# A change to a kernel

A Trainium2 kernel in Tile for eight cores. Each change is traced through the code before it is run; then its result is given, and at the end why.

## The inputs

From the reference program:

~~~python
kernel_name = 'mk_flamingo_gated_d1_seqx_r4_421739'
~~~

The reference program's inputs, by name, type and shape, before any split over the cores:

~~~text
x: bfloat16 [2, 1024, 256]
ctx_1024: bfloat16 [2, 77, 256]
fside_BxS2_0: bfloat16 [2, 77]
g_xattn: bfloat16 [1]
g_ffn: bfloat16 [1]
L0_xattn_Wq: bfloat16 [256, 1024]
L0_xattn_Wk: bfloat16 [256, 1024]
L0_xattn_Wv: bfloat16 [256, 1024]
L0_xattn_Wo: bfloat16 [1024, 256]
L0_ffn_wr: bfloat16 [256, 8]
L0_ffn_br: bfloat16 [8]
L0_ffn_w1: bfloat16 [8, 256, 1024]
L0_ffn_b1: bfloat16 [8, 1024]
L0_ffn_w2: bfloat16 [8, 1024, 256]
L0_ffn_b2: bfloat16 [8, 256]
~~~

## The kernel

This version passes the check below.

~~~python
from contextlib import ExitStack
import concourse.bass as bass
from concourse import mybir
from concourse.libnrt import CoreAddress, get_dma_mask_from_physical
from concourse.masks import make_identity
from concourse.replica_groups import logical_to_physical_core_id
F32 = mybir.dt.float32
BF = mybir.dt.bfloat16
I32 = mybir.dt.int32
F16 = mybir.dt.float16
U32 = mybir.dt.uint32
ALU = mybir.AluOpType
ACT = mybir.ActivationFunctionType
AX = mybir.AxisListType
EPS = 1e-5
def input_shard_spec():
    return {
        "x": ("core_a", ("core_b", "hbm"), None),
        "ctx_1024": ("core_a", None, None),
        "fside_BxS2_0": ("core_a", None),
        "L0_xattn_Wv": (None, ("core_b", "hbm")),
    }
def kernel(tc, ins, outs):
    nc = tc.nc
    x = ins["x"][0]
    ctx = ins["ctx_1024"][0]
    S = 77
    with tc.sbuf_pool(name="sb", bufs=1) as sb, tc.psum_pool(name="ps", bufs=8) as ps, tc.manual_schedule():
        uid = [0]
        def T(shape, dt, name):
            return sb.tile(shape, dt, name=name)
        zz = T([128, 256], BF, "zz")
        def PB(dt=F32, warm=0):
            uid[0] += 1
            p = ps.tile([128, 512 if dt == F32 else 1024], dt, name=f"ps{uid[0]}", tag="ps")
            o = p[:].bitcast(F32) if dt == BF else p[:]
            for _ in range(warm):
                nc.tensor.matmul(o[:, 0:256], lhsT=zz[:, 0:128], rhs=zz[:], start=True, stop=True)
            return p
        def fill(n):
            PB(F32, n)
        xb = T([128, 2, 256], BF, "xb")
        cb = T([S, 256], BF, "cb")
        Wq = T([128, 2, 1024], BF, "Wq")
        Wk = T([128, 2, 1024], BF, "Wk")
        Wv = T([128, 2, 256], BF, "Wv")
        Wo = T([128, 8, 256], BF, "Wo")
        W1 = T([128, 8, 2, 1024], BF, "W1")
        W2K = [(0, 6), (6, 7), (7, 8)]
        W2 = [T([128, 8, k1 - k0, 256], BF, f"W2{k0}") for k0, k1 in W2K]
        wr = T([128, 2, 8], BF, "wr")
        br = T([128, 8], F32, "br")
        row = T([1, 96], BF, "row")
        b1 = T([8, 1024], BF, "b1")
        b2 = T([8, 256], BF, "b2")
        wkv = ins["L0_xattn_Wk"].rearrange("(k p) f -> p k f", p=128)
        wqv = ins["L0_xattn_Wq"].rearrange("(k p) f -> p k f", p=128)
        nc.sync.dma_start(out=xb[:], in_=x.rearrange("(t p) f -> p t f", p=128))
        nc.scalar.dma_start(out=Wk[:, :, 0:512], in_=wkv[:, :, 0:512])
        nc.sync.dma_start(out=cb[:], in_=ctx)
        nc.scalar.dma_start(out=Wq[:, :, 0:512], in_=wqv[:, :, 0:512])
        nc.sync.dma_start(out=Wk[:, :, 512:1024], in_=wkv[:, :, 512:1024])
        nc.sync.dma_start(out=Wq[:, :, 512:1024], in_=wqv[:, :, 512:1024])
        nc.scalar.preload_act_table(ACT.Exp)
        nc.sync.dma_start(out=row[:, 16:16 + S], in_=ins["fside_BxS2_0"][:, :])
        nc.sync.dma_start(out=Wv[:], in_=ins["L0_xattn_Wv"].rearrange("(k p) f -> p k f", p=128))
        nc.sync.dma_start(out=Wo[:], in_=ins["L0_xattn_Wo"].rearrange("(j p) f -> p j f", p=128))
        small = [
            [(wr[:], ins["L0_ffn_wr"].rearrange("(p k) e -> p k e", k=2))],
            [(row[:, 0:1], ins["g_xattn"][None, :]), (row[:, 1:2], ins["g_ffn"][None, :])],
            [(row[:, 2:10], ins["L0_ffn_br"][None, :])],
            [(b1[:], ins["L0_ffn_b1"][:, :])],
            [(b2[:], ins["L0_ffn_b2"][:, :])],
        ]
        def load_w1(e, hold=None, k0=0, k1=2):
            if hold:
                hold(out=W1[0:1, e, k0, 0:2], in_=zz[0:1, 0:2])
            nc.sync.dma_start(out=W1[:, e, k0:k1], in_=ins["L0_ffn_w1"][e].rearrange("(k p) f -> p k f", p=128)[:, k0:k1])
            for dst, src in small[e] if k1 == 2 and e < len(small) else []:
                nc.sync.dma_start(out=dst, in_=src)
        w2v = ins["L0_ffn_w2"].rearrange("e (k p) h -> p e k h", p=128)
        def load_w2():
            for e in range(8):
                nc.sync.dma_start(out=W2[0][:, e], in_=w2v[:, e, 0:6])
            for k, e0, e1 in ((6, 0, 4), (7, 0, 4), (6, 4, 8), (7, 4, 6), (7, 6, 8)):
                nc.sync.dma_start(out=W2[k - 5][:, e0:e1, 0], in_=w2v[:, e0:e1, k])
        pieces = [(i, h) for i in range(2) for h in range(2)]
        every = [T([64, 7, 256], BF, f"every{i}{h}") for i, h in pieces]
        nc.vector.memset(zz[:], 0.0)
        ident = T([128, 128], BF, "ident")
        make_identity(nc, ident[:])
        mhalf = T([128, 2], F32, "mhalf")
        nc.vector.memset(mhalf[:], -0.5)
        nmx = [T([128, 128], BF, f"nmx{i}") for i in range(2)]
        for t in nmx:
            nc.vector.memset(t[:], 0.0)
        vm = T([S, 4, 65], BF, "vm")
        nc.vector.memset(vm[:, :, 64:65], 1.0)
        vall = T([S, 4, 4, 65], BF, "vall")
        ones = T([128, 128], BF, "ones")
        nc.vector.memset(ones[:], 1.0)
        selb = T([128, 8 * S], BF, "selb")
        nc.vector.memset(selb[:], 0.0)
        sel = selb[:].rearrange("p (h s) -> p h s", s=S)
        nc.gpsimd.memset(every[0][:].bitcast(F32), 0.0)
        nc.gpsimd.memset(every[1][:].bitcast(F32), 0.0)
        nc.gpsimd.memset(every[3][:, 4:7].bitcast(F32), 0.0)
        nc.vector.memset(every[2][:], 0.0)
        nc.vector.memset(every[3][:, 0:4], 0.0)
        mv1 = [T([128, 2], F32, f"mv1{i}") for i in range(2)]
        st1 = [T([128, 6], F32, f"st1{i}") for i in range(2)]
        rs1 = [T([128, 1], F32, f"rs1{i}") for i in range(2)]
        ve1 = [T([128, 1], F32, f"ve1{i}") for i in range(2)]
        for i in range(2):
            nc.vector.bn_stats(out=st1[i][:], in_=xb[:, i])
            nc.vector.bn_aggr(out=mv1[i][:], in_=st1[i][:])
            nc.vector.tensor_scalar(out=ve1[i][:], in0=mv1[i][:, 1:2], scalar1=EPS, scalar2=None, op0=ALU.add)
            nc.gpsimd.tensor_tensor(out=rs1[i][:], in0=ve1[i][:], in1=mhalf[:, 0:1], op=ALU.pow)
            if i == 0:
                stack = ExitStack()
                cc = stack.enter_context(tc.collective(replica_groups=[list(range(8))], shared_outs=[vall[:]] + [t[:] for t in every], sems=5))
        for s in range(2):
            v = sel[64 * s:64 * s + 64]
            nc.gpsimd.affine_select(out=v, in_=v, pattern=[[-1, 8], [0, S]], compare_op=ALU.not_equal, fill=1.0, base=0, channel_multiplier=1)
        triU = T([128, 128], BF, "triU")
        iota = T([128, 8, 64], F16, "iota")
        iota8 = T([128, 8], F32, "iota8")
        base = T([128, 2, 8], BF, "base")
        iotaO = T([128, 64], F16, "iotaO")
        thr = T([128, 3, 8], F32, "thr")
        sid = T([128, 5], F32, "sid")
        identh = T([128, 128], F16, "identh")
        identf = T([128, 128], F32, "identf")
        wrf = T([128, 2, 8], F32, "wrf")
        def later():
            nc.gpsimd.memset(triU[:], 1.0)
            nc.gpsimd.affine_select(out=triU[:], in_=triU[:], pattern=[[1, 128]], compare_op=ALU.is_gt, fill=0.0, base=0, channel_multiplier=-1)
            nc.gpsimd.iota(iota[:], [[256, 8], [1, 64]], base=0, channel_multiplier=0, allow_small_or_imprecise_dtypes=True)
            nc.gpsimd.iota(iota8[:], [[1, 8]], base=0, channel_multiplier=0, allow_small_or_imprecise_dtypes=True)
            nc.gpsimd.iota(base[:], [[0, 2], [2, 8]], base=0, channel_multiplier=0, allow_small_or_imprecise_dtypes=True)
            nc.gpsimd.iota(iotaO[:], [[1, 64]], base=64, channel_multiplier=0, allow_small_or_imprecise_dtypes=True)
            nc.gpsimd.iota(thr[:], [[64, 3], [0, 8]], base=64, channel_multiplier=0, allow_small_or_imprecise_dtypes=True)
            nc.gpsimd.iota(sid[:, 0:4], [[512, 4]], base=0, channel_multiplier=1, allow_small_or_imprecise_dtypes=True)
            nc.gpsimd.iota(sid[:, 4:5], [[0, 1]], base=64, channel_multiplier=1, allow_small_or_imprecise_dtypes=True)
            nc.gpsimd.tensor_scalar(out=sid[64:128, 0:4], in0=sid[64:128, 0:4], scalar1=192.0, scalar2=None, op0=ALU.add)
            nc.gpsimd.tensor_scalar(out=sid[64:128, 4:5], in0=sid[64:128, 4:5], scalar1=-64.0, scalar2=None, op0=ALU.add)
            nc.gpsimd.tensor_copy(out=identh[:], in_=ident[:])
            nc.gpsimd.tensor_copy(out=identf[:], in_=ident[:])
            nc.gpsimd.tensor_copy(out=wrf[:], in_=wr[:])
        xn = [T([128, 256], BF, f"xn{i}") for i in range(2)]
        xnT = [T([128, 2, 128], BF, f"xnT{i}") for i in range(2)]
        cT = T([128, 2, S], BF, "cT")
        qT = {(i, a): T([128, 4, 128], BF, f"qT{i}{a}") for i in range(2) for a in range(2)}
        kT = [T([128, 4, S], BF, f"kT{b}") for b in range(2)]
        indf = T([S, 1], F32, "indf")
        tg = T([128, 2], F32, "tg")
        pc = PB(BF, 14)
        for k in range(2):
            nc.tensor.transpose(pc[:, k * 80:k * 80 + S], cb[:, k * 128:(k + 1) * 128], ident[0:S, 0:S])
        nc.scalar.copy(out=cT[:], in_=pc[:, 0:160].rearrange("p (k s) -> p k s", k=2)[:, :, 0:S])
        def ln1(i):
            nc.vector.tensor_scalar(out=xn[i][:], in0=xb[:, i], scalar1=mv1[i][:, 0:1], scalar2=rs1[i][:], op0=ALU.subtract, op1=ALU.mult)
            px = PB(BF)
            for k in range(2):
                nc.tensor.transpose(px[:, k * 128:k * 128 + 128], xn[i][:, k * 128:(k + 1) * 128], ident[:])
            nc.vector.tensor_copy(out=xnT[i][:], in_=px[:, 0:256].rearrange("p (k t) -> p k t", k=2))
        def kproj(b):
            p = PB()
            for j in range(4):
                for k in range(2):
                    nc.tensor.matmul(p[:, j * S:j * S + S], lhsT=Wk[:, k, (4 * b + j) * 128:(4 * b + j + 1) * 128], rhs=cT[:, k, :], start=(k == 0), stop=(k == 1))
            nc.scalar.copy(out=kT[b][:].rearrange("p j s -> p (j s)"), in_=p[:, 0:4 * S])
        def qproj(i, a):
            p = PB()
            for j in range(4):
                for k in range(2):
                    nc.tensor.matmul(p[:, j * 128:j * 128 + 128], lhsT=Wq[:, k, (4 * a + j) * 128:(4 * a + j + 1) * 128], rhs=xnT[i][:, k, :], start=(k == 0), stop=(k == 1))
            nc.scalar.copy(out=qT[i, a][:].rearrange("p j t -> p (j t)"), in_=p[:])
        def vproj():
            pi = PB()
            nc.tensor.matmul(pi[0:S, 0:1], lhsT=row[:, 16:16 + S], rhs=ones[0:1, 0:1], start=True, stop=True)
            p = PB()
            for k in range(2):
                nc.tensor.matmul(p[0:S, 0:256], lhsT=cT[:, k, :], rhs=Wv[:, k, :], start=(k == 0), stop=(k == 1))
            nc.scalar.copy(out=indf[:], in_=pi[0:S, 0:1])
            nc.scalar.activation(vm[:, :, 0:64], p[0:S, 0:256].rearrange("p (h d) -> p h d", d=64), ACT.Copy, scale=indf[:])
            for arm in tc.SwitchCoreId([mybir.EngineType.Pool], n=128):
                q = arm.logical % 4
                total = 0
                for r in range(4):
                    peer = logical_to_physical_core_id(arm.logical - q + r)
                    to = CoreAddress.from_physical(peer)
                    cc.remote_dma(vall[:, q], vm[:], remote_sem=cc.sems[4], pid=to.pnc, routing_id=to.rid, dma_engine_mask=get_dma_mask_from_physical(arm.pa.phys, peer))
                    total += bin(get_dma_mask_from_physical(peer, arm.pa.phys)).count("1")
                cc.wait_inc(cc.sems[4], total, acquire=[vall[:]])
            later()
        def q_of(i, a, jj, s):
            return qT[i, a][64 * s:64 * s + 64, jj, :]
        def k_of(a, jj, s):
            return kT[a][64 * s:64 * s + 64, jj, :]
        nmT = [T([128, 128], BF, f"nmT{i}") for i in range(2)]
        def rowmax(i, a, w=0):
            p = [PB(), PB(F32, w)]
            for jj in range(4):
                for s in range(2):
                    nc.tensor.matmul(p[s][:, jj * S:jj * S + S], lhsT=q_of(i, a, jj, s), rhs=k_of(a, jj, s), start=True, stop=True)
            for s in range(2):
                nc.vector.tensor_reduce(out=nmx[i][:, 64 * s + 4 * a:64 * s + 4 * a + 4], in_=p[s][:, 0:4 * S].rearrange("p (j s) -> p j s", s=S), axis=AX.X, op=ALU.max, negate=True)
        def nmt(i, w=0):
            pt = PB(BF, w)
            nc.tensor.transpose(pt[:, 0:128], nmx[i][:], ident[:])
            nc.scalar.copy(out=nmT[i][:], in_=pt[:, 0:128])
        pT = {(i, a, s): T([S, 4, 128], BF, f"pT{i}{a}{s}") for i in range(2) for a in range(2) for s in range(2)}
        psc = {}
        def score(i, a, w=0):
            psc[i, a] = p = [PB(), PB(F32, w)]
            for jj in range(4):
                for s in range(2):
                    nc.tensor.matmul(p[s][0:S, jj * 128:jj * 128 + 128], lhsT=k_of(a, jj, s), rhs=q_of(i, a, jj, s), start=(jj == 0), stop=False)
        def expo(i, a):
            p = psc[i, a]
            for jj in range(4):
                for s in range(2):
                    r = slice(64 * s, 64 * s + 64)
                    nc.tensor.matmul(p[s][0:S, jj * 128:jj * 128 + 128], lhsT=sel[r, 4 * a + jj, :], rhs=nmT[i][r, :], start=False, stop=(jj == 3))
            for s in range(2):
                nc.scalar.activation(pT[i, a, s][:].rearrange("p j t -> p (j t)"), p[s][0:S], ACT.Exp, scale=0.125)
        cx = {(i, a): T([128, 4, 2, 64], BF, f"cx{i}{a}") for i in range(2) for a in range(2)}
        rc = {(i, a, s): T([128, 4], F32, f"rc{i}{a}{s}") for i in range(2) for a in range(2) for s in range(2)}
        cxT = {(i, a): [T([128, 4, 128], BF, f"cxT{i}{a}")] for i in range(2) for a in range(2)}
        cxT[1, 1] = [T([128, 2, 128], BF, f"cxT11{m}") for m in range(2)]
        x2 = [T([128, 256], F32, f"x2{i}") for i in range(2)]
        def pv(i, a):
            p = [PB(), PB()]
            for s in range(2):
                for jj in range(4):
                    nc.tensor.matmul(p[s][:, jj * 65:jj * 65 + 65], lhsT=pT[i, a, s][:, jj, :], rhs=vall[:, 2 * a + jj // 2, 2 * (jj % 2) + s, :], start=True, stop=True)
            v = [p[s][:, 0:260].rearrange("p (h d) -> p h d", d=65) for s in range(2)]
            for s in range(2):
                nc.vector.reciprocal(out=rc[i, a, s][:], in_=v[s][:, :, 64])
            for s in range(2):
                nc.vector.tensor_tensor(out=cx[i, a][:, :, s, :], in0=v[s][:, :, 0:64], in1=rc[i, a, s][:, :, None].to_broadcast([128, 4, 64]), op=ALU.mult)
        def cxt(i, a):
            n = len(cxT[i, a])
            for m, t in enumerate(cxT[i, a]):
                pt = PB(BF)
                for j in range(4 // n):
                    nc.tensor.transpose(pt[:, j * 128:(j + 1) * 128], cx[i, a][:, 4 // n * m + j].rearrange("p s d -> p (s d)"), ident[:])
                copy = nc.vector.tensor_copy if m or i + a == 0 else nc.scalar.copy
                copy(out=t[:].rearrange("p j t -> p (j t)"), in_=pt[:, 0:512 // n])
        def pair(shape, dt, name):
            return [T(shape, dt, f"{name}{i}") for i in range(2)]
        mv, st, rs, ve = T([128, 2, 2], F32, "mv"), pair([128, 6], F32, "st"), T([128, 2], F32, "rs"), T([128, 2], F32, "ve")
        nm, nmr = T([128, 2], F32, "nm"), T([128, 2], F32, "nmr")
        ctr, sc, m8 = pair([128, 8], F32, "ctr"), pair([128, 8], F32, "sc"), pair([128, 8], F32, "m8")
        i8, oh, jk, code = pair([128, 8], U32, "i8"), pair([128, 8], BF, "oh"), pair([128, 8], F32, "jk"), pair([128, 1], F32, "code")
        xn2, P = pair([128, 256], BF, "xn2_"), [pair([128, 256], BF, f"P{i}h") for i in range(2)]
        x2T = pair([128, 2, 128], F32, "x2T")
        ncs = T([128, 8], F32, "ncs")
        pw, pu, pc2 = {}, {}, {}
        ohT = T([8, 256], BF, "ohT")
        def wo(i, a):
            if a == 0:
                pw[i] = PB()
            for j in range(4):
                nc.tensor.matmul(pw[i][:, 0:256], lhsT=cxT[i, a][j * len(cxT[i, a]) // 4][:, j % (4 // len(cxT[i, a]))], rhs=Wo[:, 4 * a + j, :], start=(a == 0 and j == 0), stop=(a == 1 and j == 3))
        def wo_out(i):
            nc.vector.scalar_tensor_tensor(out=x2[i][:], in0=pw[i][:, 0:256], scalar=tg[:, 0:1], in1=xb[:, i], op0=ALU.mult, op1=ALU.add)
        def ln2(i, step):
            if step == 0:
                nc.vector.bn_stats(out=st[i][:], in_=x2[i][:])
            else:
                nc.vector.bn_aggr(out=mv[:, i], in_=st[i][:])
        def route_t(i):
            pt = PB()
            for k in range(2):
                nc.tensor.transpose(pt[:, k * 128:(k + 1) * 128], x2[i][:].rearrange("t (p k) -> t k p", k=2)[:, k], identf[:])
            nc.scalar.copy(out=x2T[i][:].rearrange("p k t -> p (k t)"), in_=pt[:, 0:256])
        def route_u(i):
            pu[i] = u = PB()
            for k in range(2):
                nc.tensor.matmul(u[:, 0:8], lhsT=x2T[i][:, k], rhs=wrf[:, k, :], start=(k == 0), stop=(k == 1))
        def xnorm(i):
            nc.gpsimd.tensor_scalar(out=xn2[i][:], in0=x2[i][:], scalar1=rs[:, i:i + 1], scalar2=nmr[:, i:i + 1], op0=ALU.mult, op1=ALU.add)
        def pick(i, step):
            if step == 0:
                nc.vector.scalar_tensor_tensor(out=ctr[i][:], in0=ncs[:], scalar=mv[:, i, 0:1], in1=pu[i][:, 0:8], op0=ALU.mult, op1=ALU.add)
            elif step == 1:
                nc.vector.scalar_tensor_tensor(out=sc[i][:], in0=ctr[i][:], scalar=rs[:, i:i + 1], in1=br[:], op0=ALU.mult, op1=ALU.add)
            elif step == 2:
                nc.vector.max(out=m8[i][:], in_=sc[i][:])
            elif step == 3:
                nc.vector.max_index(out=i8[i][:], in_max=m8[i][:], in_values=sc[i][:])
            else:
                nc.vector.tensor_scalar(out=oh[i][:], in0=iota8[:], scalar1=i8[i][:, 0:1], scalar2=None, op0=ALU.is_equal)
        def route_c(i):
            pc2[i] = c = PB()
            nc.tensor.matmul(c[:, 0:8], lhsT=ones[:], rhs=base[:, 0], start=True, stop=False)
            if i:
                nc.tensor.matmul(c[:, 0:8], lhsT=ones[:], rhs=oh[0][:], start=False, stop=False)
            nc.tensor.matmul(c[:, 0:8], lhsT=triU[:], rhs=oh[i][:], start=False, stop=True)
        def slot(i, step):
            if step == 0:
                nc.vector.scalar_tensor_tensor(out=jk[i][:], in0=pc2[i][:, 0:8], scalar=1.0, in1=oh[i][:], op0=ALU.mult, op1=ALU.mult, accum_out=code[i][:])
            else:
                for h in range(2):
                    nc.vector.tensor_scalar(out=P[i][h][:], in0=iota[:, 4 * h:4 * h + 4].rearrange("p e c -> p (e c)"), scalar1=code[i][:], scalar2=None, op0=ALU.is_equal)
        codeh = T([128, 2], F16, "codeh")
        codeB = T([128, 256], F16, "codeB")
        PT = [T([128, 256], BF, f"PT{g}") for g in range(4)]
        pcb = []
        def code_t(step):
            if step:
                nc.scalar.copy(out=codeB[:], in_=pcb[0][:, 0:256])
                return
            p = PB()
            pcb.append(p)
            for i in range(2):
                nc.tensor.matmul(p[:, i * 128:(i + 1) * 128], lhsT=codeh[:, i:i + 1].to_broadcast([128, 128]), rhs=identh[:], start=(i == 0), stop=(i == 1))
        po = {}
        def oh_t():
            p = PB(BF)
            for i in range(2):
                nc.tensor.transpose(p[0:8, i * 128:(i + 1) * 128], oh[i][:], ident[:])
            nc.scalar.copy(out=ohT[:], in_=p[0:8, 0:256])
        def slot_t(g):
            nc.vector.tensor_scalar(out=PT[g][:], in0=codeB[:], scalar1=sid[:, g:g + 1], scalar2=None, op0=ALU.is_equal)
        def residual(i):
            po[i] = PB()
            nc.tensor.matmul(po[i][:, 0:256], lhsT=ohT[:, i * 128:(i + 1) * 128], rhs=b2[:], start=True, stop=False)
        fill(2)
        ln1(0)
        fill(1)
        kproj(0)
        qproj(0, 0)
        ln1(1)
        load_w1(0)
        kproj(1)
        load_w1(1, None, 0, 1)
        qproj(0, 1)
        rowmax(0, 0)
        load_w1(1, nc.vector.tensor_copy, 1, 2)
        vproj()
        load_w1(2)
        for e in range(3, 8):
            load_w1(e)
        load_w2()
        qproj(1, 0)
        rowmax(0, 1)
        qproj(1, 1)
        rowmax(1, 0)
        score(0, 0)
        nmt(0)
        rowmax(1, 1)
        expo(0, 0)
        score(0, 1)
        nmt(1)
        expo(0, 1)
        pv(0, 0)
        score(1, 0)
        expo(1, 0)
        pv(0, 1)
        score(1, 1)
        expo(1, 1)
        cxt(0, 0)
        pv(1, 0)
        cxt(0, 1)
        wo(0, 0)
        pv(1, 1)
        pcs = PB()
        for k in range(2):
            nc.tensor.matmul(pcs[:, 0:8], lhsT=ones[:], rhs=wr[:, k, :], start=(k == 0), stop=False)
        nc.tensor.matmul(pcs[:, 8:16], lhsT=ones[0:1, :], rhs=row[:, 2:10], start=False, stop=True)
        pt = PB()
        nc.tensor.matmul(pt[:, 0:2], lhsT=ones[0:1, :], rhs=row[:, 0:2], start=True, stop=True)
        nc.scalar.activation(tg[:], pt[:, 0:2], ACT.Tanh)
        cxt(1, 0)
        wo(0, 1)
        wo_out(0)
        cxt(1, 1)
        nc.vector.tensor_scalar(out=ncs[:], in0=pcs[:, 0:8], scalar1=-1.0, scalar2=None, op0=ALU.mult)
        nc.vector.tensor_copy(out=br[:], in_=pcs[:, 8:16])
        wo(1, 0)
        wo(1, 1)
        route_t(0)
        b1T = T([128, 8, 8], F32, "b1T")
        pb = PB(BF)
        for f in range(8):
            nc.tensor.transpose(pb[:, 8 * f:8 * f + 8], b1[:, f * 128:(f + 1) * 128], ident[0:8, 0:8])
        ln2(0, 0)
        wo_out(1)
        ln2(0, 1)
        ln2(1, 0)
        ln2(1, 1)
        nc.vector.tensor_scalar(out=ve[:], in0=mv[:, :, 1], scalar1=EPS, scalar2=None, op0=ALU.add)
        nc.gpsimd.tensor_scalar(out=nm[:], in0=mv[:, :, 0], scalar1=-1.0, scalar2=None, op0=ALU.mult)
        nc.gpsimd.tensor_tensor(out=rs[:], in0=ve[:], in1=mhalf[:], op=ALU.pow)
        nc.gpsimd.tensor_tensor(out=nmr[:], in0=nm[:], in1=rs[:], op=ALU.mult)
        xnorm(0)
        xnorm(1)
        route_t(1)
        nc.scalar.copy(out=b1T[:].rearrange("p f e -> p (f e)"), in_=pb[:, 0:64])
        nc.scalar.preload_act_table(ACT.Gelu)
        route_u(0)
        route_u(1)
        pick(0, 0)
        pick(1, 0)
        pick(0, 1)
        pick(1, 1)
        fill(8)
        pick(0, 2)
        pick(1, 2)
        pick(0, 3)
        pick(1, 3)
        pick(0, 4)
        pick(1, 4)
        route_c(0)
        route_c(1)
        pn = PB()
        for i in range(2):
            nc.tensor.matmul(pn[:, 0:8], lhsT=ones[:], rhs=oh[i][:], start=(i == 0), stop=(i == 1))
        oh_t()
        fill(2)
        slot(0, 0)
        slot(1, 0)
        for i in range(2):
            nc.scalar.copy(out=codeh[:, i:i + 1], in_=code[i][:])
        slot(0, 1)
        slot(1, 1)
        pg = [[PB() for h in range(2)] for k in range(2)]
        def gather(i):
            for h in range(2):
                for k in range(2):
                    nc.tensor.matmul(pg[k][h][:, 0:256], lhsT=xn2[i][:, k * 128:(k + 1) * 128], rhs=P[i][h][:], start=(i == 0), stop=(i == 1))
        gather(0)
        v24 = T([128, 3, 8], F32, "v24")
        cm = T([128, 8], F32, "cm")
        ce = T([128, 8], U32, "ce")
        more = T([128, 1], I32, "more")
        nc.vector.tensor_tensor(out=v24[:], in0=pn[:, None, 0:8].to_broadcast([128, 3, 8]), in1=thr[:], op=ALU.subtract)
        nc.vector.max(out=cm[:], in_=v24[:].rearrange("p j e -> p (j e)"))
        nc.vector.max_index(out=ce[:], in_max=cm[:], in_values=v24[:].rearrange("p j e -> p (j e)"))
        nc.vector.tensor_scalar(out=more[:], in0=cm[:, 1:2], scalar1=0.0, scalar2=None, op0=ALU.is_gt)
        xsT = [[T([128, 256], BF, f"xsT{k}{h}") for h in range(2)] for k in range(2)]
        gather(1)
        code_t(0)
        for i in range(2):
            residual(i)
        for h in range(2):
            nc.scalar.copy(out=xsT[0][h][:], in_=pg[0][h][:, 0:256])
            nc.vector.tensor_copy(out=xsT[1][h][:], in_=pg[1][h][:, 0:256])
        class Block:
            def __init__(self, n, bank=None):
                self.n, self.bank = n, bank
                self.ef, self.oe = T([128, 1], F32, f"ef{n}"), T([128, 8], F32, f"oe{n}")
                self.c, self.P = pair([128, 1], F32, f"c{n}_"), pair([128, 64], BF, f"P{n}_")
                self.s = T([128, 1], F32, f"s{n}")
                self.b = [T([128, 8, 8 >> m], F32, f"b{n}{m}") for m in range(4)]
                self.xs = T([128, 2, 64], BF, f"xs{n}")
                self.PT = T([128, 256], BF, f"PT{n}_")
                self.h, self.hp = T([128, 8, 64], BF, f"h{n}"), T([128, 8, 64], F32, f"hp{n}")
                self.W1 = T([128, 2, 1024], BF, f"W1{n}")
                self.W2 = [T([128, k1 - k0, 256], BF, f"W2{n}{k0}") for k0, k1 in W2K]
                self.y = T([128, 256], BF, f"y{n}")
            def find(self, eng):
                eng.tensor_copy(out=self.ef[:], in_=ce[:, self.n:self.n + 1])
                self.e = ce
                sh = self.ef
                if self.n:
                    j, e, sh = (T([128, 1], F32, f"{v}{self.n}") for v in ("j", "e", "sh"))
                    g = T([128, 1], F32, f"g{self.n}")
                    self.e = T([128, 8], U32, f"eu{self.n}")
                    eng.tensor_scalar(out=g[:], in0=self.ef[:], scalar1=8.0, scalar2=None, op0=ALU.is_ge)
                    eng.tensor_scalar(out=j[:], in0=self.ef[:], scalar1=16.0, scalar2=g[:], op0=ALU.is_ge, op1=ALU.add)
                    eng.tensor_scalar(out=g[:], in0=j[:], scalar1=-8.0, scalar2=self.ef[:], op0=ALU.mult, op1=ALU.add)
                    eng.tensor_copy(out=self.ef[:], in_=g[:])
                    eng.tensor_copy(out=self.e[:, self.n:self.n + 1], in_=g[:])
                    eng.tensor_scalar(out=sh[:], in0=j[:], scalar1=0.25, scalar2=g[:], op0=ALU.mult, op1=ALU.add)
                for i in range(2):
                    eng.tensor_scalar(out=self.c[i][:], in0=sh[:], scalar1=-256.0, scalar2=code[i][:], op0=ALU.mult, op1=ALU.add)
                    eng.tensor_scalar(out=self.P[i][:], in0=iotaO[:], scalar1=self.c[i][:], scalar2=None, op0=ALU.is_equal)
                eng.tensor_scalar(out=self.s[:], in0=sh[:], scalar1=256.0, scalar2=sid[:, 4:5], op0=ALU.mult, op1=ALU.add)
                eng.tensor_scalar(out=self.oe[:], in0=iota8[:], scalar1=self.ef[:], scalar2=None, op0=ALU.is_equal)
                eng.tensor_tensor(out=self.b[0][:], in0=b1T[:], in1=self.oe[:, None, :].to_broadcast([128, 8, 8]), op=ALU.mult)
                for n in range(3):
                    m = 4 >> n
                    eng.tensor_tensor(out=self.b[n + 1][:], in0=self.b[n][:, :, 0:m], in1=self.b[n][:, :, m:2 * m], op=ALU.add)
            def psum(self):
                return self.bank or PB()
            def gather(self):
                p = self.psum()
                for k in range(2):
                    for i in range(2):
                        nc.tensor.matmul(p[:, 64 * k:64 * k + 64], lhsT=xn2[i][:, k * 128:(k + 1) * 128], rhs=self.P[i][:], start=(k == 0 and i == 0), stop=(k == 1 and i == 1))
                nc.scalar.copy(out=self.xs[:].rearrange("p k c -> p (k c)"), in_=p[:, 0:128])
            def copy_w1(self):
                self.ev = nc.vector.value_load(self.e[0:1, self.n:self.n + 1], min_val=0, max_val=7)
                nc.vector.tensor_copy(out=self.W1[:], in_=W1[:, bass.ds(self.ev, 1)].rearrange("p o k f -> p (o k) f"))
            def copy_w2(self, n):
                nc.vector.tensor_copy(out=self.W2[n][:], in_=W2[n][:, bass.ds(self.ev, 1)].rearrange("p o k h -> p (o k) h"))
            def w1(self):
                p = self.psum()
                for f in range(8):
                    for k in range(2):
                        nc.tensor.matmul(p[:, 64 * f:64 * f + 64], lhsT=self.W1[:, k, f * 128:(f + 1) * 128], rhs=self.xs[:, k], start=(f == 0 and k == 0), stop=(f == 7 and k == 1))
                nc.vector.tensor_tensor(out=self.hp[:], in0=p[:].rearrange("p (e c) -> p e c", e=8), in1=self.b[3][:].to_broadcast([128, 8, 64]), op=ALU.add)
                nc.scalar.activation(self.h[:], self.hp[:], ACT.Gelu)
            def w2(self, n, direct=False):
                if n == 0:
                    self.py = self.psum()
                k0, k1 = W2K[n]
                for k in range(k0, k1):
                    s = (k + 1) % 2
                    rhs = W2[n][:, bass.ds(self.pe, 1), 0, :].rearrange("p o h -> p (o h)") if direct else self.W2[n][:, k - k0]
                    nc.tensor.matmul(self.py[64 * s:64 * s + 64, 0:256], lhsT=self.h[:, k], rhs=rhs, start=(k < 2), stop=(k > 5))
                if k1 == 8:
                    nc.scalar.copy(out=self.y[:], in_=self.py[:, 0:256])
            def slot_t(self):
                nc.vector.tensor_scalar(out=self.PT[:], in0=codeB[:], scalar1=self.s[:], scalar2=None, op0=ALU.is_equal)
            def back(self, last=False, tiles=(0, 1)):
                back(self.PT, self.y, last, tiles)
        blk = Block(0)
        blk.find(nc.gpsimd)
        blk.copy_w1()
        hT = [T([128, 512], BF, f"hT{f}") for f in range(8)]
        hp = [T([128, 512], F32, f"hp{f}") for f in range(4)] * 2
        for f in range(8):
            p = PB()
            for e in range(8):
                for k in range(2):
                    nc.tensor.matmul(p[:, 64 * e:64 * e + 64], lhsT=W1[:, e, k, f * 128:(f + 1) * 128], rhs=xsT[k][e // 4][:, 64 * (e % 4):64 * (e % 4) + 64], start=(e == 0 and k == 0), stop=(e == 7 and k == 1))
            if f == 4:
                blk.gather()
            nc.vector.tensor_tensor(out=hp[f][:].rearrange("p (e c) -> p e c", e=8), in0=p[:].rearrange("p (e c) -> p e c", e=8), in1=b1T[:, f, :, None].to_broadcast([128, 8, 64]), op=ALU.add)
            nc.scalar.activation(hT[f][:], hp[f][:], ACT.Gelu)
            if f == 0:
                code_t(1)
        blk.w1()
        blk.pe = nc.tensor.value_load(blk.e[0:1, 0:1], min_val=0, max_val=7)
        blk.copy_w2(0)
        for n in range(4):
            slot_t(n)
        blk.slot_t()
        yb = [T([128, 256], BF, f"yb{g}") for g in range(4)]
        py = [PB() for g in range(4)]
        def w2(k, g):
            for s in range(2):
                nc.tensor.matmul(py[g][64 * s:64 * s + 64, 0:256], lhsT=hT[k][:, g * 128 + 64 * s:g * 128 + 64 * s + 64], rhs=W2[max(0, k - 5)][:, 2 * g + s, k if k < 6 else 0], start=(k == 0), stop=(k == 7))
        fo = [T([128, 256], BF, f"fo{i}") for i in range(2)]
        def back(pt, y, last=False, tiles=(0, 1)):
            for i in tiles:
                for s in range(2):
                    nc.tensor.matmul(po[i][64 * s:64 * s + 64, 0:256], lhsT=pt[:, 128 * i + 64 * s:128 * i + 64 * s + 64], rhs=y[:], start=False, stop=last)
        def slots(g, tiles=(0, 1)):
            back(PT[g], yb[g], False, tiles)
        for g in range(4):
            for k in range(6):
                w2(k, g)
        blk.w2(0)
        with tc.If(nc.values_load(more[0:1, 0:1], engines=[mybir.EngineType.PE, mybir.EngineType.DVE, mybir.EngineType.Activation]) > 0, preferred_fallthrough_block=False):
            bank = PB()
            for n in (1, 2):
                rare = Block(n, bank)
                rare.find(nc.vector)
                rare.gather()
                rare.copy_w1()
                rare.w1()
                for half in range(3):
                    rare.copy_w2(half)
                    rare.w2(half)
                rare.slot_t()
                rare.back()
        def yout(g):
            if g == 3:
                nc.vector.tensor_copy(out=yb[g][:], in_=py[g][:, 0:256])
            else:
                nc.scalar.copy(out=yb[g][:], in_=py[g][:, 0:256])
        blk.copy_w2(1)
        for g in range(2):
            for k in range(6, 8):
                w2(k, g)
            yout(g)
        w2(6, 2)
        w2(6, 3)
        blk.w2(1)
        w2(7, 2)
        yout(2)
        slots(0)
        w2(7, 3)
        yout(3)
        slots(1, [0])
        blk.w2(2, True)
        slots(1, [1])
        slots(2)
        for i in range(2):
            slots(3, [i])
            blk.back(True, [i])
            nc.vector.scalar_tensor_tensor(out=fo[i][:], in0=po[i][:, 0:256], scalar=tg[:, 1:2], in1=x2[i][:], op0=ALU.mult, op1=ALU.add)
        rows = outs[0][:, :, :].flatten_outer_dims()
        ov = rows.rearrange("(r t p) f -> p r t f", p=128, t=2)
        oh4 = rows.rearrange("(r t h p) f -> h p r t f", p=64, t=2, h=2)
        for arm in tc.SwitchCoreId([mybir.EngineType.Pool], n=128):
            rank = arm.logical % 8
            first = logical_to_physical_core_id(arm.logical - rank)
            if rank:
                to = CoreAddress.from_physical(first)
                mask = get_dma_mask_from_physical(arm.pa.phys, first)
                for n, (i, h) in enumerate(pieces):
                    cc.remote_dma(every[n][:, rank - 1], fo[i][64 * h:64 * h + 64, :], remote_sem=cc.sems[n], pid=to.pnc, routing_id=to.rid, dma_engine_mask=mask)
            else:
                total = sum(bin(get_dma_mask_from_physical(logical_to_physical_core_id(arm.logical + r), arm.pa.phys)).count("1") for r in range(1, 8))
                for n in range(4):
                    cc.wait_inc(cc.sems[n], total, acquire=[every[n][:]])
        stack.close()
        for i in range(2):
            nc.scalar.dma_start(out=ov[:, 0, i], in_=fo[i][:])
        for n, (i, h) in enumerate(pieces):
            nc.sync.dma_start(out=oh4[h, :, 1:8, i], in_=every[n][:])
~~~

## The check

Each version is built for the chip and then run in the instruction-level simulator with its race detector on. The run must end, and the outputs must be finite and agree with the reference within bounds. A version can fail by a data race, a semaphore race, a deadlock, NaN or inf, wrong values, a read of memory that it has not written, or a refusal by the build. The simulator fills memory that was never written with NaN and refuses most reads of bytes that still belong to an earlier tile. Tile gives a tile its slot at its first write; tiles of one tag take their slots in the order in which the code first writes them, while other ready work may be reordered; a deadlock over slots is found when the kernel is built.

## Change 1, to the kernel above

~~~diff
--- before.py
+++ after.py
@@ -440,7 +440,7 @@
         nc.vector.tensor_tensor(out=v24[:], in0=pn[:, None, 0:8].to_broadcast([128, 3, 8]), in1=thr[:], op=ALU.subtract)
         nc.vector.max(out=cm[:], in_=v24[:].rearrange("p j e -> p (j e)"))
         nc.vector.max_index(out=ce[:], in_max=cm[:], in_values=v24[:].rearrange("p j e -> p (j e)"))
-        nc.vector.tensor_scalar(out=more[:], in0=cm[:, 1:2], scalar1=0.0, scalar2=None, op0=ALU.is_gt)
+        nc.vector.tensor_scalar(out=more[:], in0=cm[:, 0:1], scalar1=0.0, scalar2=None, op0=ALU.is_gt)
         xsT = [[T([128, 256], BF, f"xsT{k}{h}") for h in range(2)] for k in range(2)]
         gather(1)
         code_t(0)
@@ -514,12 +514,12 @@
                     rhs = W2[n][:, bass.ds(self.pe, 1), 0, :].rearrange("p o h -> p (o h)") if direct else self.W2[n][:, k - k0]
                     nc.tensor.matmul(self.py[64 * s:64 * s + 64, 0:256], lhsT=self.h[:, k], rhs=rhs, start=(k < 2), stop=(k > 5))
                 if k1 == 8:
-                    nc.scalar.copy(out=self.y[:], in_=self.py[:, 0:256])
+                    nc.vector.tensor_copy(out=self.y[:], in_=self.py[:, 0:256])
             def slot_t(self):
                 nc.vector.tensor_scalar(out=self.PT[:], in0=codeB[:], scalar1=self.s[:], scalar2=None, op0=ALU.is_equal)
             def back(self, last=False, tiles=(0, 1)):
                 back(self.PT, self.y, last, tiles)
-        blk = Block(0)
+        blk = Block(1)
         blk.find(nc.gpsimd)
         blk.copy_w1()
         hT = [T([128, 512], BF, f"hT{f}") for f in range(8)]
@@ -536,7 +536,7 @@
             if f == 0:
                 code_t(1)
         blk.w1()
-        blk.pe = nc.tensor.value_load(blk.e[0:1, 0:1], min_val=0, max_val=7)
+        blk.pe = nc.tensor.value_load(blk.e[0:1, blk.n:blk.n + 1], min_val=0, max_val=7)
         blk.copy_w2(0)
         for n in range(4):
             slot_t(n)
@@ -559,7 +559,7 @@
         blk.w2(0)
         with tc.If(nc.values_load(more[0:1, 0:1], engines=[mybir.EngineType.PE, mybir.EngineType.DVE, mybir.EngineType.Activation]) > 0, preferred_fallthrough_block=False):
             bank = PB()
-            for n in (1, 2):
+            for n in (0, 2):
                 rare = Block(n, bank)
                 rare.find(nc.vector)
                 rare.gather()
@@ -571,10 +571,7 @@
                 rare.slot_t()
                 rare.back()
         def yout(g):
-            if g == 3:
-                nc.vector.tensor_copy(out=yb[g][:], in_=py[g][:, 0:256])
-            else:
-                nc.scalar.copy(out=yb[g][:], in_=py[g][:, 0:256])
+            nc.scalar.copy(out=yb[g][:], in_=py[g][:, 0:256])
         blk.copy_w2(1)
         for g in range(2):
             for k in range(6, 8):
@@ -588,9 +585,8 @@
         slots(0)
         w2(7, 3)
         yout(3)
-        slots(1, [0])
         blk.w2(2, True)
-        slots(1, [1])
+        slots(1)
         slots(2)
         for i in range(2):
             slots(3, [i])
~~~

### Trace

1. Hunks in order.
   - `more` now tests `cm[:, 0:1]` instead of `cm[:, 1:2]`.
   - `Block.w2` copies `self.py` (one PSUM bank, 256 fp32) to `self.y` on VectorE instead of ScalarE.
   - `blk = Block(1)`, with `find(nc.gpsimd)` as before, so the `if self.n:` part of `find` now runs on GpSimd with tiles `g1`, `j1`, `sh1`, `eu1`.
   - The TensorE `value_load` takes column `blk.n`.
   - The loop in `tc.If` covers blocks 0 and 2.
   - `yout(3)` moves from VectorE to ScalarE.
   - `slots(1, [0])` and `slots(1, [1])` merge into `slots(1)` after `blk.w2(2, True)`.

2. Meaning of `cm`. `pn` holds tokens per expert, `thr` holds 64, 128, 192, and `v24[j, e]` is count minus 64(j+1). Entry 0 of `cm` is the largest. For one expert, j=0 beats j=1 by 64, so the top index is always in 0..7. A positive entry k means overflow block k holds tokens. Before, block 0 ran always and blocks 1 and 2 ran if `cm[1] > 0`. Now block 1 runs always, and blocks 0 and 2 run if `cm[0] > 0`.

3. Is any overflow dropped?
   - `cm[0] <= 0`: no overflow anywhere, and block 1 is empty.
   - `cm[0] > 0 >= cm[1]`: block 0 runs in the branch, and 1 and 2 are empty.
   - `cm[1] > 0`: all three run.
   
   Each index is handled once in every case. Had the test stayed on `cm[1]`, the middle case would lose tokens; `in0=cm[:, 0:1]` closes that.

4. Does an empty block add anything? Say expert 3 has 40 tokens and `ce[1]=3`. `code` for that expert runs 768..807, `c = code - 768` gives 0..39, and `iotaO` is 64..127, so `P` is zero. `xs` is zero, `h` is gelu of the bias, and `y` is finite and nonzero. `s = 768 + sid`, with `sid[:, 4]` in 64..127, gives 832..895, which no `codeB` value of expert 3 meets. `PT` is zero and the contribution is zero. Tokens of expert 4 start at 1024, outside the range.

5. `find` for n=1 on GpSimd, by numbers. `ef=13`: `g = 13>=8 = 1`, `j = (13>=16)+1 = 1`, `g = 1*-8+13 = 5`, `ef=5`, `eu1[:,1]=5`, `sh = 0.25+5`. Then `c = code - 1344`, which is 256*5+64: slots 64..127 of the shifted count. `ef=16`: g=1, j=2, e=0. `ef=3`: j=0, e=3. The range is 0..7, so `min_val=0, max_val=7` holds. All values are small integers or quarters and exact in fp32.

6. Are those operands legal on GpSimd? All are SBUF; no PSUM is named in `find` (`b1T`, `ce`, `code`, `sid`, `iota8`, `iotaO` are SBUF tiles). An immediate with a `[P,1]` second scalar is already used there in `scalar1=-256.0, scalar2=code[i][:]`, and comparison ops in `is_equal`. The cast F32 to U32 in `tensor_copy` on GpSimd is new; the Trainium skill lists `tensor_copy` for the engine and gives no rule against this cast, while `ce` U32 to F32 already runs there. The values are whole, so rounding has no effect. A small doubt remains over the build.
   In the `if self.n:` part every read of a tile that GpSimd wrote is on the same partition that was written, and all its operands start at partition 0, so the page on GpSimd's unsynchronised cores does not bite there: core k reads only its own 16 partitions.

7. Who writes the bytes of `eu1` before its reads? `eng.tensor_copy(out=self.e[:, self.n:self.n + 1], in_=g[:])` writes column 1 on all partitions. The VectorE load reads `self.e[0:1, self.n:self.n + 1]`, column 1. The TensorE load now reads `blk.e[0:1, blk.n:blk.n + 1]`, also column 1. Column 0 of `eu1` is never written, and the old index `0:1` would have read it; the edit avoids this. Tile `e1` is made and never accessed, so it takes no bytes anyone reads.

8. Does VectorE waiting on GpSimd make a cycle? `blk.copy_w1()` on VectorE now waits for `eu1`. GpSimd waits for `ce`, `code` (VectorE, earlier in the code) and `b1T` (ScalarE, earlier). `b1T`'s source `pb` is written much earlier by TensorE. Nothing in `find` waits for VectorE work after `copy_w1`. TensorE's `blk.gather()` at f=4 waits for `self.P` from the same GpSimd stream. The f=0 adds on VectorE follow `copy_w1` and thus wait a little longer; TensorE's next banks wait for them, but GpSimd does not wait for TensorE. No cycle.

9. Block 0 inside the branch. `find(nc.vector)` reads `ce[:, 0:1]`, sets `self.e = ce`, and `copy_w1` loads `ce[0:1, 0:1]`, in 0..7 by step 2. Engines in the branch: TensorE (gather, w1, w2, back), VectorE (find, copies, adds, PT, now `y`), ScalarE (`xs`, gelu). All three are in `engines=[PE, DVE, Activation]`. GpSimd has no work there.
   `direct` stays False, so `self.pe` is not needed by rare blocks; `self.W2[half]` is copied before `rare.w2(half)` for each half. The set of tile names for blocks 0, 1, 2 is the same as before, so SBUF does not grow.

10. PSUM in the branch. Live banks: `po` 2, `py` 4, `blk.py` 1, `bank` 1, which makes 8 of 8. Within `bank`, `gather`, `w1` and `w2` reuse the one tile in sequence, each read ordered by Tile before the next write. `y`'s copy on VectorE reads `bank` after k=7; block 2's `gather` writes it afterwards with a tracked write-after-read. In `w2`, k=0 starts half s=1 and k=1 starts half s=0, different quadrants; k=6 and 7 end them. `rare.back()` adds to `po`, begun by `residual` with `start=True`, with no later start.

11. The new `y` copy at the tail. After `blk.w2(2, True)`, VectorE copies `blk.py`; `blk.back(True, [i])` reads `y` on TensorE, then VectorE computes `fo`. VectorE reaches the copy before `fo[0]`, so no inversion. VectorE may read PSUM and write bf16 to SBUF. `yout(3)` on ScalarE reads `py[3]` after `w2(7, 3)`; `slots(3, [i])` reads `yb[3]` later. ScalarE then has the output DMA queue, which waits on `fo` and stands after `yout(3)`. No cycle.

12. `slots(1)` merged: four matmuls into `po[0]` and `po[1]` reading `yb[1]`, produced by `yout(1)` earlier. Totals are unchanged: each of `yb[0..3]` and `blk.y` goes once to each tile, and `last` is True only for `blk.back`. The order of fp32 addition into `po[0]` and `po[1]` does not shift with the merge.

13. Ties in `max`/`max_index`: with `cm[0] == cm[1]` the answer depends on how equal values are indexed. For positive ties both versions use `ce[0]` and `ce[1]` together, so the result is the same. For nonpositive ties, block 1 now uses `ce[1]` where it was skipped; a repeated index is harmless by step 4. The Trainium skill does not say what index a duplicate gets; for a nonpositive tie only a not-found code would harm, and both values are present in `v24`.

14. Weighing. No fault followed from a step. The branch may now be taken on cores where it was skipped, but its chain is complete by steps 9 and 10. The riskiest new access is the pair of register loads from `eu1`, closed by the column-1 write in `find` and the `blk.n` index. Residual doubt: the GpSimd cast and tie indices. The forecast is a pass.

Verdict before the run: it passes the check (chance of passing: 88 in 100).

### Result

The version passed the check.

## Why change 1 passed

A near version read memory that it had not written, or went out of bounds:

~~~text
concourse.bass_interp.WorkerFailure: Worker process crashed during simulation: 1 (exit code 1), 2 (exit code 1), 3 (exit code 1), 4 (exit code 1), 5 (exit code 1), 6 (exit code 1), 7 (exit code 1), 8 (exit code 1)
Worker 1 raised RuntimeError: Attempt to read data for sbuf tensor eu1_1440 (id: 162) accessed memory that's uninitialized
(The other workers' errors are in this exception's `raised`, and on stderr.)
~~~

From that version to this one:

~~~diff
--- before.py
+++ after.py
@@ -515,5 +515,5 @@
                     nc.tensor.matmul(self.py[64 * s:64 * s + 64, 0:256], lhsT=self.h[:, k], rhs=rhs, start=(k < 2), stop=(k > 5))
                 if k1 == 8:
-                    nc.scalar.copy(out=self.y[:], in_=self.py[:, 0:256])
+                    nc.vector.tensor_copy(out=self.y[:], in_=self.py[:, 0:256])
             def slot_t(self):
                 nc.vector.tensor_scalar(out=self.PT[:], in0=codeB[:], scalar1=self.s[:], scalar2=None, op0=ALU.is_equal)
@@ -537,5 +537,5 @@
                 code_t(1)
         blk.w1()
-        blk.pe = nc.tensor.value_load(blk.e[0:1, 0:1], min_val=0, max_val=7)
+        blk.pe = nc.tensor.value_load(blk.e[0:1, blk.n:blk.n + 1], min_val=0, max_val=7)
         blk.copy_w2(0)
         for n in range(4):
@@ -572,8 +572,5 @@
                 rare.back()
         def yout(g):
-            if g == 3:
-                nc.vector.tensor_copy(out=yb[g][:], in_=py[g][:, 0:256])
-            else:
-                nc.scalar.copy(out=yb[g][:], in_=py[g][:, 0:256])
+            nc.scalar.copy(out=yb[g][:], in_=py[g][:, 0:256])
         blk.copy_w2(1)
         for g in range(2):
@@ -589,7 +586,6 @@
         w2(7, 3)
         yout(3)
-        slots(1, [0])
         blk.w2(2, True)
-        slots(1, [1])
+        slots(1)
         slots(2)
         for i in range(2):
~~~

The place most likely to break is the expert index of the always-run block. With `blk = Block(1)`, `find` leaves `self.e = ce` behind and sets `self.e = T([128, 8], U32, f"eu{self.n}")`. It then writes one column only: `eng.tensor_copy(out=self.e[:, self.n:self.n + 1], in_=g[:])`, column 1 of `eu1`. `copy_w1` reads that column on VectorE. The TensorE load must read it too, and `blk.e[0:1, blk.n:blk.n + 1]` does.

The near version kept `blk.e[0:1, 0:1]`. Its run stopped with "Attempt to read data for sbuf tensor eu1_1440 ... accessed memory that's uninitialized": column 0 of `eu1` has no writer. The message names no instruction, but of the differing lines only that load reads `eu1`, and the passing version keeps every other read of it, so that load is the reader. In the original kernel the same `0:1` was safe because `Block(0)` has `self.e = ce`, which `max_index` fills in all 8 columns.

The deciding rule, that a register load may not read never-written bytes, comes from the message and the stated check. The numerical side holds because `more` tests `cm[:, 0:1]` and the branch runs blocks 0 and 2, so each overflow entry is served once. An empty block's `P` and `PT` are zero.

On a chip. No chip run of this version is shown, and a pass in the simulator leaves that open.

The trace in hindsight. Step 7 decided it: column 0 of `eu1` is never written, and "the old index `0:1` would have read it". The near run bears that out.

Step 4 recounts correctly: for expert 3 with j=0, `code` 768..807 gives `c` 0..39, below the 64..127 of `iotaO`. Step 6 left the GpSimd U32 cast as a doubt; the pass settles it for the build and simulator only. Step 13 rested partly on unknown tie indexing, which the pass does not settle in general.

To carry over. When a block's number changes and its index tile is chosen by that number, check every engine's register load of the tile against the one column that is written, including loads outside the class with a fixed column.
